# A change to a kernel

A Trainium2 kernel in raw Bass. Each change is traced through the code before it is run; then its result is given, and at the end why.

## The inputs

From the reference program:

~~~python
kernel_name = 'mk_gnn_ffn_d1_gnn_r32_9ae4b2'
~~~

The reference program's inputs, by name, type and shape:

~~~text
x: float32 [3125, 256]
src: int32 [50000]
dst: int32 [50000]
L0_gnn_Wq: float32 [256, 256]
L0_gnn_Wk: float32 [256, 256]
L0_gnn_Wv: float32 [256, 256]
L0_gnn_O_w: float32 [256, 256]
L0_gnn_O_b: float32 [256]
L0_gnn_ln1_w: float32 [256]
L0_gnn_ln1_b: float32 [256]
L0_gnn_f1_w: float32 [256, 512]
L0_gnn_f1_b: float32 [512]
L0_gnn_f2_w: float32 [512, 256]
L0_gnn_f2_b: float32 [256]
L0_gnn_ln2_w: float32 [256]
L0_gnn_ln2_b: float32 [256]
L0_gnn_gru_w_ih: float32 [256, 768]
L0_gnn_gru_w_hh: float32 [256, 768]
L0_gnn_gru_b_ih: float32 [768]
L0_gnn_gru_b_hh: float32 [768]
L0_ffn_Wg: float32 [256, 8]
L0_ffn_bg: float32 [8]
L0_ffn_bias: float32 [8]
L0_ffn_W1: float32 [8, 256, 512]
L0_ffn_b1: float32 [8, 512]
L0_ffn_W2: float32 [8, 512, 256]
L0_ffn_b2: float32 [8, 256]
~~~

## The kernel

This version passes the check below. Parts that the changes do not touch are left out, as marked.

~~~python
import concourse.bass as bass
from concourse import mybir
from contextlib import ExitStack
def gnn_moe_layer(nc, x, src, dst, Wq, Wk, Wv, O_w, O_b, ln1_w, ln1_b, f1_w, f1_b, f2_w, f2_b,
                  ln2_w, ln2_b, w_ih, w_hh, b_ih, b_hh, Wg, bg, gbias, W1, b1, W2, b2, out):
    f32, f16, i32, u32 = mybir.dt.float32, mybir.dt.float16, mybir.dt.int32, mybir.dt.uint32
    ALU, ACT, AX = mybir.AluOpType, mybir.ActivationFunctionType, mybir.AxisListType.X
    ds = bass.ds
    N, D = x.shape
    C = D // 128
    H, DH = 8, 32
    HG = 128 // DH
    G = H // HG
    QB = 448
    NB = -(-N // QB)
    NP = NB * QB
    T = 4
    NT = QB // T
    E = src.shape[0]
    EK = 4
    EG = -(-E // (EK * 128))
    ELAST = E - (EG - 1) * EK * 128
    RING = 8
    NTT = NB * T
    FAR = 1000000
    SPLIT = 512
    F = f1_w.shape[1]
    FT = F // 128
    NE, FE = W1.shape[0], W1.shape[2]
    ET = FE // 128
    SCALE = float(DH) ** -0.5
    EPS = 1e-5
    LAST = N - (NB - 1) * QB
    LROWS = LAST - (T - 1) * NT
    x1_rows = nc.dram_tensor("x1_rows", (NP, D), f32, kind="Internal").ap()
    x1_split = nc.dram_tensor("x1_split", (NP, 2 * D), f16, kind="Internal").ap()
    ctx = ExitStack()
    with ctx:
        def sb(name, shape, dt=f32):
            return ctx.enter_context(nc.sbuf_tensor(name, shape, dt))
        def sem(name):
            return ctx.enter_context(nc.semaphore(name))
        WB = sb("WB", [128, NE * C * FE + NE * ET * D])
# ... lines 44 to 49 left out
        qkv = WB[0:NT, o:o + 2 * 3 * D].rearrange("p (r w) -> p r w", r=2)
        o += 2 * 3 * D
        prod = WB[0:NT, o:o + H * H * DH]
        o += H * H * DH
        scores = WB[0:NT, o:o + H * H]
# ... lines 55 to 57 left out
        WU = C * FE
# ... lines 59 to 61 left out
        RB = sb("RB", [128, RING * EK * 2 * D], f16)
        x1s = RB[0:NT, 0:NTT * 2 * D].rearrange("p (i w d) -> p i w d", i=NTT, w=2)
        WQKV = sb("WQKV", [128, C * 3 * D])
        wqkv = WQKV[:, :].rearrange("p (c w) -> p c w", c=C)
        vecs = WQKV[0:NT, :].rearrange("p (v d) -> p v d", v=6)
# ... lines 67 to 73 left out
        bhh = sb("bhh", [128, 3 * C])
        brz = sb("brz", [128, 2 * C])
        b1s = sb("b1s", [128, NE, ET])
        b2s = sb("b2s", [NE, D])
        Wgs = sb("Wgs", [128, C, NE])
        gb = sb("gb", [NT, 2, NE])
        hT = sb("hT", [128, C, QB])
        yT = [sb(f"yT{l}", [128, 2 * C * QB], f16) for l in range(2)]
        HD = sb("HD", [128, 2 * ET * QB])
        hid16 = HD[:, :].bitcast(f16).rearrange("p (r l f n) -> p r l f n", r=2, l=2, f=ET)
        relu32 = sb("relu32", [128, ET, QB])
        x1 = [HD[0:NT, r * T * D:(r + 1) * T * D].rearrange("p (t d) -> p t d", t=T) for r in range(2)]
        h = sb("h", [NT, T, D])
        acc = sb("acc", [NT, 2 * T * D])
        xd = sb("xd", [NT, T, D])
        x1b = sb("x1b", [NT, T, D])
        gates = sb("gates", [128, 4 * C * QB])
        rT, zT, nT, uT = (gates[:, i * C * QB:(i + 1) * C * QB].rearrange("p (c n) -> p c n", c=C) for i in range(4))
        fh = gates[:, 0:FT * QB].rearrange("p (f n) -> p f n", f=FT)
        attT = nT
        STAGES = 3
        stage = [gates[:, r * WU:(r + 1) * WU] for r in range(STAGES)]
        edge_i = gates[0:EG, 0:2 * EK * 128].bitcast(i32).rearrange("p (w e) -> p w e", w=2)
        edge_f = gates[0:EG, 2 * EK * 128:4 * EK * 128].rearrange("p (w e) -> p w e", w=2)
        ident = sb("ident", [128, 128])
        mean_var = sb("mean_var", [NT, NTT, 2])
        rstd = sb("rstd", [NT, NTT])
        stats = sb("stats", [NT, T, 6])
        halfneg = sb("halfneg", [NT, T])
# ... lines 103 to 119 left out
        before = sb("before", [NTT, NTT])
# ... lines 121 to 133 left out
        combT = sb("combT", [NE, QB])
        iota8 = sb("iota8", [NT, NE])
        dmv = sb("dmv", [NT, T, 2])
        dsd = sb("dsd", [NT, T])
        drs = sb("drs", [NT, T])
        pair = [ctx.enter_context(nc.psum_tensor(f"pair{i}", [128, 2, 512], f32)) for i in range(4)]
        bank = [pair[i // 2][:, i % 2, :] for i in range(8)]
        def by_nodes(p):
            return pair[p][0:NT, :, :].rearrange("p a (u d) -> p (a u) d", u=2)
        S = {}
        for name in ("w_in x_in0 x_in1 x_in2 x_in3 x_in4 x_in5 x_in6 consts pad_set edges_in edges_f edges_tr tables "
                     "hit_done hit_tr rng_done rng_tr ranges "
                     "st_done mv_done pool_ve rstd_done ln_done tr_done tr_act proj qkv_done sc_done ex_done x1_done x1_hi x1_lo x1_stored0 x1_stored1 x1_out chain "
                     "idx_in rows_ready gath0 gath1 gath2 gath3 gath4 gath5 gath6 gath7 onehot_set row_used agg att "
                     "dw_in d_small dw_prep stage_in0 stage_in1 stage_in2 w_hi w_lo "
                     "d_x x1b_in d_hT d_hTe d_ho d_mv d_sd d_h d_f1 d_fT d_f2 d_g1 d_g2 d_tr d_u d_w d_n d_gT d_gn d_x2 d_y d_lg "
                     "d_dd d_ex d_comb d_cT d_cTe d_b2 d_acc0 d_yl d_h1 d_he d_lo d_ye d_acc d_out0 d_out1").split():
            S[name] = sem(name)
        WS = 256.0
        CREDIT = RING * EK
        block = ctx.enter_context(nc.Block())
        def col(t, c, w=1):
            return t[:, c:c + w] if isinstance(c, int) else t[:, ds(c, w)]
        def half(t, b, size):
            return t[:, (b % 2) * size:(b % 2 + 1) * size] if isinstance(b, int) else t[:, ds((b % 2) * size, size)]
        def acc_of(b):
            return half(acc, b, T * D).rearrange("p (t d) -> p t d", t=T)
        def yT_of(l, b):
            return half(yT[l], b, C * QB).rearrange("p (c n) -> p c n", c=C)
        def groups_of(eng, i):
            first = eng.value_load(col(ranges, i), min_val=0, max_val=EG - 1)
            count = eng.value_load(col(ranges, NTT + i), min_val=1, max_val=EG)
            done = eng.value_load(col(ranges, 2 * NTT + i), min_val=0, max_val=(NTT - 1) * EG)
            return first, count, done
        def group(first, n):
            return nc.s_assert_within(first + n, 0, EG - 1, skip_runtime_bounds_check_because="a tile's groups end with the last group")
        @block.sync
        def _(sp):
# ... lines 172 to 195 left out
            for b in range(NB):
                sp.wait_ge(S["x1_done"], T * (b + 1))
                sp.dma_start(x1_rows[b * QB:(b + 1) * QB, :].rearrange("(t p) d -> p t d", p=NT), x1[b % 2]).then_inc(S[f"x1_stored{b % 2}"], 16)
                sp.wait_ge(S["x1_lo"], T * (b + 1))
                sp.dma_start(x1_split[b * QB:(b + 1) * QB, :].rearrange("(t p) d -> p t d", p=NT), x1s[:, b * T:(b + 1) * T, :, :].rearrange("p t w d -> p t (w d)")).then_inc(S["x1_out"], 16)
            for v, a in enumerate((O_b, ln1_w, ln1_b, f2_b, ln2_w, ln2_b)):
                sp.dma_start(vecs[:, v, :], a.partition_broadcast(NT)).then_inc(S["dw_in"], 16)
            sp.wait_ge(S["x1_stored0"], 16 * (NB - NB // 2))
            sp.wait_ge(S["x1_out"], 16 * NB)
            sp.dma_start(xd[:, :, :], x[0:QB, :].rearrange("(t p) d -> p t d", p=NT)).then_inc(S["d_x"], 16)
            sp.dma_start(x1b[:, :, :], x1_rows[0:QB, :].rearrange("(t p) d -> p t d", p=NT)).then_inc(S["x1b_in"], 16)
            sp.wait_ge(S["tables"], 2)
            sp.wait_ge(S["ranges"], 1)
# ... lines 209 to 216 left out
            def load_indices(u, g):
                sp.wait_ge(S["rows_ready"], u + 1)
                sp.wait_ge(S["idx_in"], u * 16 + 16)
                sp.dma_start(idx[:, ds((u % RING) * EK, EK)], src_tab[:, ds(g * EK, EK)]).then_inc(S["idx_in"], 16)
# ... lines 221 to 229 left out
            sp.wait_ge(S["d_out0"], 16 * (NB + 1))
        @block.gpsimd
        def _(pool):
            nc.gpsimd.memset(halfneg[:, :], -0.5).then_inc(S["consts"], 1)
            nc.gpsimd.memset(ident[:, :], 0.0).then_inc(S["consts"], 1)
            nc.gpsimd.memset(before[:, :], 1.0).then_inc(S["consts"], 1)
            nc.gpsimd.memset(eps_t[:, :], EPS).then_inc(S["consts"], 1)
            pool.wait_ge(S["consts"], 4)
            nc.gpsimd.affine_select(out=ident[:, :], in_=ident[:, :], compare_op=ALU.not_equal, fill=1.0, base=0,
                                    pattern=[[-1, 128]], channel_multiplier=1).then_inc(S["consts"], 1)
            nc.gpsimd.affine_select(out=before[:, :], in_=before[:, :], compare_op=ALU.is_gt, fill=0.0, base=0,
                                    pattern=[[1, NTT]], channel_multiplier=-1).then_inc(S["consts"], 1)
            for to, step, base in ((iota8, 1, 0), (lane, 1, 0), (tile_neg, -NT, 0), (tile_lo, NT, 0), (group_no, 1, -EG)):
                nc.gpsimd.iota(to[:, :], pattern=[[step, to.shape[1]]], base=base, channel_multiplier=0,
                               allow_small_or_imprecise_dtypes=True).then_inc(S["consts"], 1)
            for b in range(NB):
                pool.wait_ge(S["mv_done"], T * (b + 1))
                nc.gpsimd.tensor_scalar(ve[:, :], mean_var[:, T * b:T * b + T, 1], EPS, None, ALU.add).then_inc(S["pool_ve"], 1)
                pool.wait_ge(S["pool_ve"], b + 1)
                nc.gpsimd.tensor_tensor(rstd[:, T * b:T * b + T], ve[:, :], halfneg[:, :], ALU.pow).then_inc(S["rstd_done"], 1)
            pool.nop().then_inc(S["rows_ready"], RING)
            pool.wait_ge(S["rstd_done"], NB)
            pool.wait_ge(S["ranges"], 1)
            pool.wait_ge(S["x1_out"], 16 * NB)
            _, count, done = groups_of(pool, NTT - 1)
            rounds = (done + count + (RING - 1)) // RING
            def gathers(m):
                for place in range(RING):
                    u = m * RING + place
                    pool.wait_ge(S["idx_in"], u * 16 + 32)
                    pool.wait_ge(S["row_used"], u * EK + EK)
                    pool.nop(nofuse=True)
                    for k in range(EK):
                        at = (place * EK + k) * 2 * D
                        pool.indirect_dma_start(RB[:, at:at + 2 * D], None, x1_split,
                                                bass.IndirectOffsetOnAxis(ap=idx[:, place * EK + k:place * EK + k + 1], axis=0)).then_inc(S[f"gath{place}"], 16)
                    if place > 0:
                        pool.wait_ge(S[f"gath{place - 1}"], m * (EK * 16) + EK * 16)
                        pool.nop().then_inc(S["rows_ready"], 1)
                    elif not isinstance(m, int):
                        pool.wait_ge(S[f"gath{RING - 1}"], m * (EK * 16))
                        pool.nop().then_inc(S["rows_ready"], 1)
            gathers(0)
            with pool.Fori(0, rounds - 1) as m:
                gathers(m + 1)
            pool.wait_ge(S[f"gath{RING - 1}"], rounds * (EK * 16))
            pool.nop().then_inc(S["rows_ready"], 1)
        @block.scalar
        def _(act):
            def high_part(i):
                act.wait_ge(S["x1_done"], i + 1)
                nc.scalar.copy(x1s[:, i, 0, :], x1[i // T % 2][:, i % T, :]).then_inc(S["x1_hi"], 1)
            def heads(i):
                act.wait_ge(S["sc_done"], i + 1)
                nc.scalar.activation(probs[:, i % 2, :], shifted_s[:, i % 2, :], ACT.Exp, scale=SCALE).then_inc(S["ex_done"], 1)
            for b in range(NB):
                act.wait_ge(S["tr_done"], b + 1)
                if b >= 2:
                    act.wait_ge(S["proj"], T * (b - 1))
                nc.scalar.copy(xnT[:, b % 2, :, :], pair[b % 2][:, :, 0:QB]).then_inc(S["tr_act"], 1)
                for t in range(T):
                    i = T * b + t
                    act.wait_ge(S["proj"], i + 1)
                    if i >= 2:
                        act.wait_ge(S["x1_done"], i - 1)
                    nc.scalar.copy(qkv[:, i % 2, :], pair[2 + i % 2][0:NT, :, :].rearrange("p a n -> p (a n)")[:, 0:3 * D]).then_inc(S["qkv_done"], 1)
                    if i >= 2:
                        high_part(i - 2)
# ... lines 298 to 301 left out
            high_part(NTT - 1)
            act.wait_ge(S["x1_lo"], NTT)
            for j in range(2 * NE):
                act.wait_ge(S[f"stage_in{j % STAGES}"], 16 * (j // STAGES + 1))
# ... lines 306 to 308 left out
            def turned(b, n, to):
                act.wait_ge(S["d_hT"], b * 4 + (n + 1))
                nc.scalar.copy(to, pair[3][:, :, 0:QB]).then_inc(S["d_hTe"], 1)
            def deviation(b, n):
                act.wait_ge(S["d_mv"], b * 3 + (n + 1))
                nc.scalar.activation(dsd[:, :], dmv[:, :, 1], ACT.Sqrt, bias=eps_t[:, 0:1]).then_inc(S["d_sd"], 1)
            def ffn(b):
                act.wait_ge(S["d_f1"], b + 1)
                for f in range(FT):
                    nc.scalar.activation(fh[:, f, :], bank[4 + f][:, 0:QB], ACT.Relu, bias=f1b[:, f:f + 1]).then_inc(S["d_fT"], 1)
            def gate_r(b):
                act.wait_ge(S["d_g1"], b + 1)
                for m in range(C):
                    nc.scalar.activation(rT[:, m, :], pair[2][:, m, 0:QB], ACT.Tanh, bias=brz[:, m:m + 1], scale=0.5).then_inc(S["d_tr"], 1)
            def gate_z(b):
                act.wait_ge(S["d_g2"], b + 1)
                for m in range(C):
                    nc.scalar.activation(zT[:, m, :], pair[2][:, m, 0:QB], ACT.Tanh, bias=brz[:, C + m:C + m + 1], scale=0.5).then_inc(S["d_tr"], 1)
            def gate_n(b):
                act.wait_ge(S["d_w"], b + 1)
                for m in range(C):
                    nc.scalar.activation(nT[:, m, :], uT[:, m, :], ACT.Tanh, bias=bih[:, 2 * C + m:2 * C + m + 1]).then_inc(S["d_n"], 1)
            def y_turned(b):
                act.wait_ge(S["d_hT"], b * 4 + 4)
                nc.scalar.copy(hT[:, :, :], pair[3][:, :, 0:QB])
                nc.scalar.copy(yT_of(0, b), pair[3][:, :, 0:QB]).then_inc(S["d_hTe"], 1)
            def top_exp(b):
                act.wait_ge(S["d_dd"], b + 1)
                nc.scalar.activation(eg[:, :], gap[:, :], ACT.Exp).then_inc(S["d_ex"], 1)
            def comb_turned(b):
                act.wait_ge(S["d_cT"], b + 1)
                nc.scalar.copy(combT[:, :], bank[7][0:NE, 0:QB]).then_inc(S["d_cTe"], 1)
            def relu(b, e):
                for f in range(ET):
                    act.wait_ge(S["d_h1"], b * (NE * ET) + (e * ET + f + 1))
                    if e >= 2 and f == 0:
                        act.wait_ge(S["d_ye"], b * NE + (e - 1))
                    if not (isinstance(b, int) and b == 0 and e == 0):
                        act.wait_ge(S["d_lo"], b * (NE * ET) + ((e - 1) * ET + f + 1))
                    nc.scalar.activation(relu32[:, f, :], bank[f % 2][:, 0:QB], ACT.Relu, bias=b1s[:, e, f:f + 1], scale=1.0 / WS)
                    nc.scalar.activation(hid16[:, e % 2, 0, f, :], bank[f % 2][:, 0:QB], ACT.Relu, bias=b1s[:, e, f:f + 1], scale=1.0 / WS).then_inc(S["d_he"], 1)
            def load_x(b):
                act.wait_ge(S["d_acc0"], b)
                if isinstance(b, int):
                    full = QB if b < NB - 1 else (T - 1) * NT
                    act.dma_start(xd[:, 0:full // NT, :], x[b * QB:b * QB + full, :].rearrange("(t p) d -> p t d", p=NT)).then_inc(S["d_x"], 16)
                    if b == NB - 1:
                        act.dma_start(xd[0:LROWS, T - 1, :], x[b * QB + full:N, :]).then_inc(S["d_x"], 16)
                else:
                    act.dma_start(xd[:, :, :], x[ds(b * QB, QB), :].rearrange("(t p) d -> p t d", p=NT)).then_inc(S["d_x"], 16)
            def load_x1(b):
                act.wait_ge(S["att"], b * 2)
                part = x1_rows[b * QB:(b + 1) * QB, :] if isinstance(b, int) else x1_rows[ds(b * QB, QB), :]
                act.dma_start(x1b[:, :, :], part.rearrange("(t p) d -> p t d", p=NT)).then_inc(S["x1b_in"], 16)
            def store(b):
                act.wait_ge(S["d_acc"], b * NE + NE)
                if isinstance(b, int) and b == NB - 1:
                    full = (T - 1) * NT
                    act.dma_start(out[b * QB:b * QB + full, :].rearrange("(t p) d -> p t d", p=NT), acc_of(b)[:, 0:T - 1, :]).then_inc(S["d_out0"], 16)
                    act.dma_start(out[b * QB + full:N, :], acc_of(b)[0:LROWS, T - 1, :]).then_inc(S["d_out0"], 16)
                else:
                    part = out[b * QB:(b + 1) * QB, :] if isinstance(b, int) else out[ds(b * QB, QB), :]
                    act.dma_start(part.rearrange("(t p) d -> p t d", p=NT), acc_of(b)).then_inc(S["d_out0"], 16)
            def both(x, b, a):
                more = b is not None
                def R(e):
                    if x is not None:
                        relu(x, e)
# ... lines 377 to 420 left out
        def _(dve):
            nlink = [0]
            def link(ins):
                nlink[0] += 1
                ins.then_inc(S["chain"], 1)
                dve.wait_ge(S["chain"], nlink[0])
            nc.vector.memset(edge_i[:, 0, :], 0).then_inc(S["pad_set"], 1)
            nc.vector.memset(edge_i[:, 1, :], FAR).then_inc(S["pad_set"], 1)
            nc.vector.memset(x_in[:, NB - 1, T - 1, :], 0.0).then_inc(S["pad_set"], 1)
            nc.vector.memset(zrow[:, :], 0.0).then_inc(S["pad_set"], 1)
            def low_part(i):
                dve.wait_ge(S["x1_hi"], i + 1)
                nc.vector.tensor_tensor(x1s[:, i, 1, :], x1[i // T % 2][:, i % T, :], x1s[:, i, 0, :], ALU.subtract).then_inc(S["x1_lo"], 1)
            def heads_scores(i):
                r = i % 2
                dve.wait_ge(S["qkv_done"], i + 1)
                q_ = qkv[:, r, 0:D].rearrange("p (h d) -> p h d", h=H).unsqueeze(2).to_broadcast([NT, H, H, DH])
                k_ = qkv[:, r, D:2 * D].rearrange("p (g d) -> p g d", g=H).unsqueeze(1).to_broadcast([NT, H, H, DH])
                link(nc.vector.tensor_tensor(prod.rearrange("p (h g d) -> p h g d", h=H, g=H), q_, k_, ALU.mult))
                link(nc.vector.tensor_reduce(scores, prod.rearrange("p (a d) -> p a d", d=DH), AX, ALU.add))
                link(nc.vector.tensor_reduce(hmax, scores.rearrange("p (h g) -> p h g", h=H), AX, ALU.max))
                nc.vector.tensor_tensor(shifted_s[:, r, :].rearrange("p (h g) -> p h g", h=H), scores.rearrange("p (h g) -> p h g", h=H),
                                        hmax.unsqueeze(2).to_broadcast([NT, H, H]), ALU.subtract).then_inc(S["sc_done"], 1)
            def heads_out(i):
                r = i % 2
                pr = probs[:, r, :].rearrange("p (h g) -> p h g", h=H)
                dve.wait_ge(S["ex_done"], i + 1)
                link(nc.vector.tensor_reduce(hsum, pr, AX, ALU.add))
                link(nc.vector.reciprocal(hinv, hsum))
                link(nc.vector.tensor_tensor(pr, pr, hinv.unsqueeze(2).to_broadcast([NT, H, H]), ALU.mult))
                v_ = qkv[:, r, 2 * D:3 * D].rearrange("p (g d) -> p d g", g=H)
                for h_ in range(H):
                    ins = nc.vector.tensor_tensor(prod.rearrange("p (h d g) -> p h d g", h=H, g=H)[:, h_, :, :], v_,
                                                  pr[:, h_:h_ + 1, :].to_broadcast([NT, DH, H]), ALU.mult)
                link(ins)
                if i % T == 0 and i >= 2 * T:
                    dve.wait_ge(S[f"x1_stored{i // T % 2}"], 16 * (i // T // 2))
                nc.vector.tensor_reduce(x1[i // T % 2][:, i % T, :], prod.rearrange("p (a g) -> p a g", g=H), AX, ALU.add).then_inc(S["x1_done"], 1)
                dve.wait_ge(S["x1_done"], i + 1)
                if i >= 1:
                    low_part(i - 1)
            def ln_block(b):
                r = b % 2
                dve.wait_ge(S[f"x_in{b}"], 32 if b == NB - 1 else 16)
                for t in range(T):
                    nc.vector.bn_stats(stats[:, t, :], x_in[:, b, t, :]).then_inc(S["st_done"], 1)
                dve.wait_ge(S["st_done"], T * (b + 1))
                for t in range(T):
                    nc.vector.bn_aggr(mean_var[:, T * b + t, :], stats[:, t, :]).then_inc(S["mv_done"], 1)
                dve.wait_ge(S["mv_done"], T * (b + 1))
                if b >= 2:
                    dve.wait_ge(S["tr_done"], b - 1)
                dve.wait_ge(S["rstd_done"], b + 1)
                for t in range(T):
                    i = T * b + t
                    nc.vector.tensor_scalar(x_ln[:, r, t, :], x_in[:, b, t, :], mean_var[:, i, 0:1], rstd[:, i:i + 1],
                                            ALU.subtract, ALU.mult).then_inc(S["ln_done"], 1)
            def edge_tables():
                dve.wait_ge(S["edges_in"], 64)
# ... lines 480 to 485 left out
                link(nc.vector.tensor_scalar(not_above[:, :], tile_lo[0:EG, :], dmax[:, 0:1], None, ALU.is_le))
                nc.vector.scalar_tensor_tensor(hit[:, :], tile_lo[0:EG, :], dmin[:, 0:1], not_above[:, :], ALU.is_ge, ALU.mult).then_inc(S["hit_done"], 1)
                dve.wait_ge(S["edges_tr"], 2)
                nc.vector.tensor_copy(src_tab[:, :].rearrange("q (p k) -> q p k", k=EK), bank[6][:, 0:EK * EG].rearrange("q (k p) -> q p k", k=EK)).then_inc(S["tables"], 1)
# ... lines 490 to 496 left out
                link(nc.vector.scalar_tensor_tensor(rng[:, 1:2], rng[:, 0:1], 1.0, rng[:, 1:2], ALU.add, ALU.max))
                nc.vector.tensor_tensor(rng[:, 2:3], rng[:, 1:2], rng[:, 0:1], ALU.subtract).then_inc(S["rng_done"], 1)
                dve.wait_ge(S["rng_tr"], 1)
                nc.vector.tensor_copy(ranges[:, :], bank[5][0:1, 0:3 * NTT]).then_inc(S["ranges"], 1)
# ... lines 501 to 512 left out
            for j in range(2 * NE):
                dve.wait_ge(S["w_hi"], j + 1)
                part = wsplit[:, j % 2, :, j // 2 * WU:(j // 2 + 1) * WU]
                nc.vector.scalar_tensor_tensor(part[:, 1, :], stage[j % STAGES], WS, part[:, 0, :], ALU.mult, ALU.subtract).then_inc(S["w_lo"], 1)
            dve.wait_ge(S["dw_in"], 16 * 11)
            dve.wait_ge(S["d_small"], 16 * 8)
            nc.vector.tensor_tensor(Wih[:, :, 0:2 * D], Wih[:, :, 0:2 * D], Whh[:, :, 0:2 * D], ALU.add).then_inc(S["dw_prep"], 1)
            nc.vector.tensor_tensor(gb[:, 0, :], gb[:, 0, :], gb[:, 1, :], ALU.add).then_inc(S["dw_prep"], 1)
            link(nc.vector.tensor_tensor(brz[:, :], bih[:, 0:2 * C], bhh[:, 0:2 * C], ALU.add))
            nc.vector.tensor_scalar(brz[:, :], brz[:, :], 0.5, None, ALU.mult).then_inc(S["dw_prep"], 1)
            dve.wait_ge(S["dw_prep"], 3)
            dve.wait_ge(S["tables"], 2)
            dve.wait_ge(S["ranges"], 1)
            d_base = nlink[0]
            D_LINKS = 26
            def edges(i):
                first, count, done = groups_of(dve, i)
                with dve.Fori(0, count) as n:
                    u = done + n
                    for k in range(EK):
                        dve.wait_ge(S["row_used"], u * EK + (CREDIT - EK + k + 1))
                        nc.vector.tensor_scalar(onehot[k][:, :], lane[:, :], dst_tab[:, ds(group(first, n) * EK + k, 1)], col(tile_neg, i),
                                                ALU.subtract, ALU.is_equal).then_inc(S["onehot_set"], 1)
            def attend(b, half_):
                if half_ == 0:
                    dve.wait_ge(S["x1b_in"], b * 16 + 16)
                dve.wait_ge(S["agg"], b * T + (2 * half_ + 2))
                ts = slice(2 * half_, 2 * half_ + 2)
                nc.vector.tensor_tensor(h[:, ts, :], x1b[:, ts, :], by_nodes(2)[:, ts, :], ALU.mult).then_inc(S["att"], 1)
            cnt = [0]
            def dl(b, ins):
                cnt[0] += 1
                ins.then_inc(S["chain"], 1)
                dve.wait_ge(S["chain"], b * D_LINKS + (d_base + cnt[0]))
            def bc(v):
                return vecs[:, v:v + 1, :].to_broadcast([NT, T, D])
            s0 = by_nodes(2)
            s1 = by_nodes(3)
            def ln(b, n, src_, dst_):
                for t in range(T):
                    last = nc.vector.bn_stats(stats[:, t, :], src_[:, t, :])
                dl(b, last)
                dve.nop(nofuse=True)
                for t in range(T):
                    last = nc.vector.bn_aggr(dmv[:, t, :], stats[:, t, :])
                last.then_inc(S["d_mv"], 1)
                dve.wait_ge(S["d_sd"], b * 3 + (n + 1))
                dl(b, nc.vector.reciprocal(drs[:, :], dsd[:, :]))
                for t in range(T):
                    last = nc.vector.tensor_scalar(dst_[:, t, :], src_[:, t, :], dmv[:, t, 0:1], drs[:, t:t + 1], ALU.subtract, ALU.mult)
                return last
            def norm1(b):
                dve.wait_ge(S["d_x"], b * 16 + (32 if isinstance(b, int) and b == NB - 1 else 16))
                dve.wait_ge(S["d_ho"], b + 1)
                mvb = mean_var[:, :, :].rearrange("p i v -> p (i v)")
                for t in range(T):
                    last = nc.vector.tensor_scalar(h[:, t, :], xd[:, t, :], col(mvb, b * (2 * T) + 2 * t), col(rstd, b * T + t), ALU.subtract, ALU.mult)
                dl(b, last)
                dl(b, nc.vector.tensor_tensor(h[:, :, :], h[:, :, :], s0, ALU.add))
                dl(b, nc.vector.tensor_tensor(h[:, :, :], h[:, :, :], bc(0), ALU.add))
                dl(b, ln(b, 0, h, h))
                dl(b, nc.vector.tensor_tensor(h[:, :, :], h[:, :, :], bc(1), ALU.mult))
                nc.vector.tensor_tensor(h[:, :, :], h[:, :, :], bc(2), ALU.add).then_inc(S["d_h"], 1)
                dve.wait_ge(S["d_h"], b * 2 + 1)
            def norm2(b):
                dve.wait_ge(S["d_f2"], b + 1)
                dl(b, nc.vector.tensor_tensor(h[:, :, :], h[:, :, :], s0, ALU.add))
                dl(b, nc.vector.tensor_tensor(h[:, :, :], h[:, :, :], bc(3), ALU.add))
                dl(b, ln(b, 1, h, h))
                dl(b, nc.vector.tensor_tensor(h[:, :, :], h[:, :, :], bc(4), ALU.mult))
                nc.vector.tensor_tensor(h[:, :, :], h[:, :, :], bc(5), ALU.add).then_inc(S["d_h"], 1)
            def gru_r(b):
                dve.wait_ge(S["d_g1"], b + 1)
                for m in range(C):
                    last = nc.vector.tensor_scalar(uT[:, m, :], pair[3][:, m, 0:QB], bhh[:, 2 * C + m:2 * C + m + 1], None, ALU.add)
                last.then_inc(S["d_u"], 1)
                dve.wait_ge(S["d_u"], b + 1)
                dve.wait_ge(S["d_tr"], b * 4 + 2)
                dl(b, nc.vector.scalar_tensor_tensor(uT, rT, 1.0, uT, ALU.add, ALU.mult))
            def gru_out(b):
                dve.wait_ge(S["d_g2"], b + 1)
                nc.vector.scalar_tensor_tensor(uT, uT, 0.5, pair[3][:, :, 0:QB], ALU.mult, ALU.add).then_inc(S["d_w"], 1)
                dve.wait_ge(S["d_n"], b * 2 + 2)
                dl(b, nc.vector.tensor_tensor(uT, hT[:, :, :], nT, ALU.subtract))
                dve.wait_ge(S["d_tr"], b * 4 + 4)
                dl(b, nc.vector.scalar_tensor_tensor(uT, zT, 1.0, uT, ALU.add, ALU.mult))
                nc.vector.scalar_tensor_tensor(uT, uT, 0.5, nT, ALU.mult, ALU.add).then_inc(S["d_gT"], 1)
            def residual(b):
                dve.wait_ge(S["d_gn"], b + 1)
                nc.vector.tensor_tensor(xd[:, :, :], xd[:, :, :], s0, ALU.add).then_inc(S["d_x2"], 1)
                dve.wait_ge(S["d_x2"], b + 1)
                ln(b, 2, xd, h).then_inc(S["d_y"], 1)
            def top2(b):
                dve.wait_ge(S["d_lg"], b + 1)
                dl(b, nc.vector.tensor_tensor(lg[:, :, :], bank[6][0:NT, 0:T * NE].rearrange("p (t e) -> p t e", t=T), gb[:, 0:1, :].to_broadcast([NT, T, NE]), ALU.add))
                dve.nop(nofuse=True)
                for t in range(T):
                    last = nc.vector.max(top[:, t, :], lg[:, t, :])
                dl(b, last)
                dve.nop(nofuse=True)
                for t in range(T):
                    last = nc.vector.max_index(topi[:, t, :], top[:, t, :], lg[:, t, :])
                dl(b, last)
                nc.vector.tensor_tensor(gap[:, :], top[:, :, 1], top[:, :, 0], ALU.subtract).then_inc(S["d_dd"], 1)
                dl(b, nc.vector.tensor_copy(topf[:, :, :], topi[:, :, 0:2]))
                for j in range(2):
                    last = nc.vector.tensor_tensor(oh[:, j, :, :], iota8[:, :].unsqueeze(1).to_broadcast([NT, T, NE]),
                                                   topf[:, :, j:j + 1].to_broadcast([NT, T, NE]), ALU.is_equal)
                dve.wait_ge(S["d_ex"], b + 1)
                dl(b, nc.vector.tensor_scalar(w1[:, :], eg[:, :], 1.0, None, ALU.add))
                dl(b, nc.vector.reciprocal(w1[:, :], w1[:, :]))
                dl(b, nc.vector.tensor_tensor(w2[:, :], eg[:, :], w1[:, :], ALU.mult))
                for j, w in enumerate((w1, w2)):
                    last = nc.vector.tensor_tensor(oh[:, j, :, :], oh[:, j, :, :], w[:, :].unsqueeze(2).to_broadcast([NT, T, NE]), ALU.mult)
                dl(b, last)
                nc.vector.tensor_tensor(comb[:, :, :], oh[:, 0, :, :], oh[:, 1, :, :], ALU.add).then_inc(S["d_comb"], 1)
                dve.wait_ge(S["d_comb"], b * 2 + 1)
                nc.vector.tensor_scalar(half(comb_ring, b, T * NE).rearrange("p (t e) -> p t e", t=T), comb[:, :, :], 1.0 / WS, None, ALU.mult).then_inc(S["d_comb"], 1)
            def y_low(b):
                dve.wait_ge(S["d_hTe"], b * 4 + 4)
                nc.vector.tensor_tensor(yT_of(1, b), pair[3][:, :, 0:QB], yT_of(0, b), ALU.subtract).then_inc(S["d_yl"], 1)
            def hidden_low(b, e):
                for f in range(ET):
                    dve.wait_ge(S["d_he"], b * (NE * ET) + (e * ET + f + 1))
                    nc.vector.tensor_tensor(hid16[:, e % 2, 1, f, :], relu32[:, f, :], hid16[:, e % 2, 0, f, :], ALU.subtract).then_inc(S["d_lo"], 1)
            def biases(b):
                dve.wait_ge(S["d_b2"], b + 1)
                if not isinstance(b, int) or b >= 2:
                    dve.wait_ge(S["d_out0"], b * 16 - 16)
                    dve.nop(nofuse=True)
                nc.vector.tensor_tensor(acc_of(b), xd[:, :, :], s1, ALU.add).then_inc(S["d_acc0"], 1)
            def combine(b, e):
                if e == 0:
                    dve.wait_ge(S["d_acc0"], b + 1)
                dve.wait_ge(S["d_ye"], b * NE + (e + 1))
                to = acc_of(b)
                for t in range(T):
                    w = comb_ring[:, (b % 2) * (T * NE) + t * NE + e:(b % 2) * (T * NE) + t * NE + e + 1] if isinstance(b, int) else comb_ring[:, ds((b % 2) * (T * NE) + (t * NE + e), 1)]
                    last = nc.vector.scalar_tensor_tensor(to[:, t, :], by_nodes(1)[:, t, :], w, to[:, t, :], ALU.mult, ALU.add)
                last.then_inc(S["d_acc"], 1)
                dve.wait_ge(S["d_acc"], b * NE + (e + 1))
            def both(x, b, a):
                cnt[0] = 0
                def A(e):
                    if x is not None:
                        combine(x, e)
                def L(e):
                    if x is not None:
                        hidden_low(x, e)
                def P(stage_):
                    if b is not None:
                        stage_(b)
                L(0)
                L(1)
                P(norm1)
                A(0)
                L(2)
                A(1)
                L(3)
                P(norm2)
                A(2)
                L(4)
                A(3)
                P(gru_r)
                L(5)
                P(gru_out)
                A(4)
                L(6)
                P(residual)
                A(5)
# ... lines 683 to 707 left out
        def _(pe):
# ... lines 709 to 722 left out
            for b in range(NB):
                if b == 0:
                    edge_tables()
                pe.wait_ge(S["ln_done"], T * (b + 1))
                if b >= 2:
                    pe.wait_ge(S["tr_act"], b - 1)
                for c in range(C):
                    for t in range(T):
                        last = nc.tensor.transpose(bank[2 * (b % 2) + c][:, t * NT:(t + 1) * NT], x_ln[:, b % 2, t, c * 128:(c + 1) * 128], ident[0:NT, 0:NT])
                last.then_inc(S["tr_done"], 1)
                pe.wait_ge(S["w_in"], 48)
                pe.wait_ge(S["tables"], 2)
                pe.wait_ge(S["ranges"], 1)
                pe.wait_ge(S["tr_act"], b + 1)
                for t in range(T):
                    i = T * b + t
                    if i >= 2:
                        pe.wait_ge(S["qkv_done"], i - 1)
                    for lo, hi in ((0, SPLIT), (SPLIT, 3 * D)):
                        for c in range(C):
                            last = nc.tensor.matmul(pair[2 + i % 2][0:NT, lo // SPLIT, 0:hi - lo], xnT[:, b % 2, c, t * NT:(t + 1) * NT], wqkv[:, c, lo:hi],
                                                    start=(c == 0), stop=(c == C - 1))
                    last.then_inc(S["proj"], 1)
            pe.nop().then_inc(S["row_used"], CREDIT)
            pe.wait_ge(S["dw_prep"], 3)
            pe.wait_ge(S["qkv_done"], NTT)
            pe.wait_ge(S["pad_set"], 4)
            def edges(i, t):
                first, count, done = groups_of(pe, i)
                to = by_nodes(2)[:, t, :]
                nc.tensor.matmul(to, zrow[:, 0:NT], zrow[:, :], start=True, stop=False)
                with pe.Fori(0, count) as n:
                    u = done + n
                    for k in range(EK):
                        if k == 0:
                            pe.wait_ge(S["rows_ready"], u + (RING + 1))
                        pe.wait_ge(S["onehot_set"], u * EK + (k + 1))
                        for w in range(2):
                            last = nc.tensor.matmul(to, onehot[k][:, :], RB[:, ds((u % RING) * (EK * 2 * D) + (2 * k + w) * D, D)], start=False, stop=False)
                        last.then_inc(S["row_used"], 1)
                nc.tensor.matmul(to, zrow[:, 0:NT], zrow[:, :], start=False, stop=True).then_inc(S["agg"], 1)
            s0 = by_nodes(2)
            s1 = by_nodes(3)
            def by_rows(dst_, lhsT, rhs, steps, done):
                for t in range(T):
                    for c in range(steps):
                        last = nc.tensor.matmul(dst_[:, t, :], lhsT[:, c, t * NT:(t + 1) * NT], rhs[:, c, :], start=(c == 0), stop=(c == steps - 1))
                last.then_inc(S[done], 1)
            def by_features(to, w, lo, rhs):
                for c in range(C):
                    last = nc.tensor.matmul(to[:, 0:QB], w[:, c, lo:lo + 128], rhs[:, c, :], start=(c == 0), stop=(c == C - 1))
                return last
            def turned():
                for c in range(C):
                    for t in range(T):
                        last = nc.tensor.transpose(pair[3][:, c, t * NT:(t + 1) * NT], h[:, t, c * 128:(c + 1) * 128], ident[0:NT, 0:NT])
                last.then_inc(S["d_hT"], 1)
            def att_turned(b):
                pe.wait_ge(S["att"], b * 2 + 2)
                if not (isinstance(b, int) and b == 0):
                    pe.wait_ge(S["d_acc0"], b)
                turned()
            def project(b):
                pe.wait_ge(S["d_hTe"], b * 4 + 1)
                by_rows(s0, attT, Ow, C, "d_ho")
            def h_turned(b, n):
                pe.wait_ge(S["d_h"], b * 2 + n)
                turned()
            def ffn_up(b):
                pe.wait_ge(S["d_hTe"], b * 4 + 2)
                for f in range(FT):
                    last = by_features(bank[4 + f], F1, f * 128, hT)
                last.then_inc(S["d_f1"], 1)
            def ffn_down(b):
                pe.wait_ge(S["d_fT"], b * FT + FT)
                by_rows(s0, fh, F2, FT, "d_f2")
            def gru_r(b):
                pe.wait_ge(S["d_hTe"], b * 4 + 3)
                for m in range(C):
                    by_features(bank[4 + m], Wih, m * 128, hT)
                for m in range(C):
                    last = by_features(bank[6 + m], Whh, (2 * C + m) * 128, hT)
                last.then_inc(S["d_g1"], 1)
            def gru_z(b):
                pe.wait_ge(S["d_tr"], b * 4 + 2)
                for m in range(C):
                    by_features(bank[4 + m], Wih, (C + m) * 128, hT)
                pe.wait_ge(S["d_u"], b + 1)
                for m in range(C):
                    last = by_features(bank[6 + m], Wih, (2 * C + m) * 128, hT)
                last.then_inc(S["d_g2"], 1)
            def gru_turned(b):
                pe.wait_ge(S["d_gT"], b + 1)
                for t in range(T):
                    for c in range(C):
                        last = nc.tensor.transpose(s0[:, t, c * 128:(c + 1) * 128], uT[:, c, t * NT:(t + 1) * NT], ident[:, :])
                last.then_inc(S["d_gn"], 1)
            def y_turned(b):
                pe.wait_ge(S["d_y"], b + 1)
                turned()
            def gate(b):
                pe.wait_ge(S["d_hTe"], b * 4 + 4)
                pe.wait_ge(S["d_yl"], b + 1)
                for t in range(T):
                    for c in range(C):
                        last = nc.tensor.matmul(bank[6][0:NT, t * NE:(t + 1) * NE], hT[:, c, t * NT:(t + 1) * NT], Wgs[:, c, :], start=(c == 0), stop=(c == C - 1))
                last.then_inc(S["d_lg"], 1)
            def comb_turned(b):
                pe.wait_ge(S["d_comb"], b * 2 + 2)
                for t in range(T):
                    last = nc.tensor.transpose(bank[7][0:NE, t * NT:(t + 1) * NT], comb[:, t, :], ident[0:NT, 0:NT])
                last.then_inc(S["d_cT"], 1)
            def out_biases(b):
                pe.wait_ge(S["d_cTe"], b + 1)
                for t in range(T):
                    last = nc.tensor.matmul(s1[:, t, :], combT[:, t * NT:(t + 1) * NT], b2s[:, :], start=True, stop=True)
                last.then_inc(S["d_b2"], 1)
            PARTS = ((0, 0), (0, 1), (1, 0))
            def up(b, e):
                for f in range(ET):
                    if f >= 2 or e >= 1:
                        pe.wait_ge(S["d_he"], b * (NE * ET) + (e * ET + f - 1))
                    for n, (wl, yl) in enumerate(PARTS):
                        for c in range(C):
                            last = nc.tensor.matmul(bank[f % 2][:, 0:QB], W1s[wl][:, e, c, f * 128:(f + 1) * 128], yT_of(yl, b)[:, c, :],
                                                    start=(n == 0 and c == 0), stop=(n == len(PARTS) - 1 and c == C - 1))
                    last.then_inc(S["d_h1"], 1)
            def down(b, e):
                pe.wait_ge(S["d_lo"], b * (NE * ET) + (e + 1) * ET)
                if not (e == 0 and isinstance(b, int) and b == 0):
                    pe.wait_ge(S["d_acc"], b * NE + e)
                for t in range(T):
                    for n, (hl, wl) in enumerate(PARTS):
                        for f in range(ET):
                            last = nc.tensor.matmul(by_nodes(1)[:, t, :], hid16[:, e % 2, hl, f, t * NT:(t + 1) * NT], W2s[wl][:, e, f, :],
                                                    start=(n == 0 and f == 0), stop=(n == len(PARTS) - 1 and f == ET - 1))
                last.then_inc(S["d_ye"], 1)
            def both(x, b, a):
                def U(e):
                    if x is not None:
                        up(x, e)
                def D_(e):
                    if x is not None:
                        down(x, e)
                def P(stage, *args):
                    if b is not None:
                        stage(b, *args)
                def G(t):
                    if a is not None:
                        edges(a * T + t, t)
# ... lines 873 to 913 left out
_INS = ['x', 'src', 'dst'] + ['L0_gnn_' + n for n in ('Wq', 'Wk', 'Wv', 'O_w', 'O_b', 'ln1_w', 'ln1_b', 'f1_w', 'f1_b', 'f2_w', 'f2_b',
        'ln2_w', 'ln2_b', 'gru_w_ih', 'gru_w_hh', 'gru_b_ih', 'gru_b_hh')] + ['L0_ffn_' + n for n in ('Wg', 'bg', 'bias', 'W1', 'b1', 'W2', 'b2')]
def kernel(**inputs):
# ... lines 917 to 922 left out
    for name in _INS:
        a = _np.ascontiguousarray(inputs[name])
        arrays[f"in_{name}_dram"] = a
        args.append(nc.dram_tensor(f"in_{name}_dram", a.shape, _mybir.dt.from_np(a.dtype), kind="ExternalInput").ap())
    args.append(nc.dram_tensor("out_0_dram", inputs["x"].shape, _mybir.dt.float32, kind="ExternalOutput").ap())
# ... lines 928 to 931 left out
~~~

## The check

Each version is built for the chip and then run in the instruction-level simulator with its race detector on. The run must end, and the outputs must be finite and agree with the reference within bounds. A version can fail by a data race, a semaphore race, a deadlock, NaN or inf, wrong values, a read of memory that it has not written, or a refusal by the build. The simulator fills memory that was never written with NaN and refuses most reads of bytes that still belong to an earlier tile.

## Change 1, to the kernel above

~~~diff
--- before.py
+++ after.py
@@ -83,10 +83,13 @@
         hid16 = HD[:, :].bitcast(f16).rearrange("p (r l f n) -> p r l f n", r=2, l=2, f=ET)
         relu32 = sb("relu32", [128, ET, QB])
         x1 = [HD[0:NT, r * T * D:(r + 1) * T * D].rearrange("p (t d) -> p t d", t=T) for r in range(2)]
+        xo = sb("xo", [NT, T, D])
         h = sb("h", [NT, T, D])
         acc = sb("acc", [NT, 2 * T * D])
-        xd = sb("xd", [NT, T, D])
-        x1b = sb("x1b", [NT, T, D])
+        xd_x1b = sb("xd_x1b", [NT, 2 * T * D])
+        xd = xd_x1b[:, 0:T * D].rearrange("p (t d) -> p t d", t=T)
+        x1b = xd_x1b[:, T * D:].rearrange("p (t d) -> p t d", t=T)
+        qk = [a[:, :].rearrange("p (h g d) -> p h g d", h=H, g=H) for a in (acc, xd_x1b)]
         gates = sb("gates", [128, 4 * C * QB])
         rT, zT, nT, uT = (gates[:, i * C * QB:(i + 1) * C * QB].rearrange("p (c n) -> p c n", c=C) for i in range(4))
         fh = gates[:, 0:FT * QB].rearrange("p (f n) -> p f n", f=FT)
@@ -143,7 +146,7 @@
         S = {}
         for name in ("w_in x_in0 x_in1 x_in2 x_in3 x_in4 x_in5 x_in6 consts pad_set edges_in edges_f edges_tr tables "
                      "hit_done hit_tr rng_done rng_tr ranges "
-                     "st_done mv_done pool_ve rstd_done ln_done tr_done tr_act proj qkv_done sc_done ex_done x1_done x1_hi x1_lo x1_stored0 x1_stored1 x1_out chain "
+                     "st_done mv_done pool_ve rstd_done ln_done tr_done tr_act proj qkv_done qk_done qk_used sc_done ex_done x1_done x1_hi x1_lo x1_stored0 x1_stored1 x1_out chain "
                      "idx_in rows_ready gath0 gath1 gath2 gath3 gath4 gath5 gath6 gath7 onehot_set row_used agg att "
                      "dw_in d_small dw_prep stage_in0 stage_in1 stage_in2 w_hi w_lo "
                      "d_x x1b_in d_hT d_hTe d_ho d_mv d_sd d_h d_f1 d_fT d_f2 d_g1 d_g2 d_tr d_u d_w d_n d_gT d_gn d_x2 d_y d_lg "
@@ -242,11 +245,23 @@
             for to, step, base in ((iota8, 1, 0), (lane, 1, 0), (tile_neg, -NT, 0), (tile_lo, NT, 0), (group_no, 1, -EG)):
                 nc.gpsimd.iota(to[:, :], pattern=[[step, to.shape[1]]], base=base, channel_multiplier=0,
                                allow_small_or_imprecise_dtypes=True).then_inc(S["consts"], 1)
-            for b in range(NB):
+            def deviations(b):
                 pool.wait_ge(S["mv_done"], T * (b + 1))
                 nc.gpsimd.tensor_scalar(ve[:, :], mean_var[:, T * b:T * b + T, 1], EPS, None, ALU.add).then_inc(S["pool_ve"], 1)
                 pool.wait_ge(S["pool_ve"], b + 1)
                 nc.gpsimd.tensor_tensor(rstd[:, T * b:T * b + T], ve[:, :], halfneg[:, :], ALU.pow).then_inc(S["rstd_done"], 1)
+            deviations(0)
+            deviations(1)
+            for i in range(NTT):
+                r = i % 2
+                pool.wait_ge(S["qkv_done"], i + 1)
+                if i >= 2:
+                    pool.wait_ge(S["qk_used"], i - 1)
+                q_ = qkv[:, r, 0:D].rearrange("p (h d) -> p h d", h=H).unsqueeze(2).to_broadcast([NT, H, H, DH])
+                k_ = qkv[:, r, D:2 * D].rearrange("p (g d) -> p g d", g=H).unsqueeze(1).to_broadcast([NT, H, H, DH])
+                nc.gpsimd.tensor_tensor(qk[r], q_, k_, ALU.mult).then_inc(S["qk_done"], 1)
+                if i % T == 0 and i > 0 and i // T + 1 < NB:
+                    deviations(i // T + 1)
             pool.nop().then_inc(S["rows_ready"], RING)
             pool.wait_ge(S["rstd_done"], NB)
             pool.wait_ge(S["ranges"], 1)
@@ -433,11 +448,11 @@
                 nc.vector.tensor_tensor(x1s[:, i, 1, :], x1[i // T % 2][:, i % T, :], x1s[:, i, 0, :], ALU.subtract).then_inc(S["x1_lo"], 1)
             def heads_scores(i):
                 r = i % 2
-                dve.wait_ge(S["qkv_done"], i + 1)
-                q_ = qkv[:, r, 0:D].rearrange("p (h d) -> p h d", h=H).unsqueeze(2).to_broadcast([NT, H, H, DH])
-                k_ = qkv[:, r, D:2 * D].rearrange("p (g d) -> p g d", g=H).unsqueeze(1).to_broadcast([NT, H, H, DH])
-                link(nc.vector.tensor_tensor(prod.rearrange("p (h g d) -> p h g d", h=H, g=H), q_, k_, ALU.mult))
-                link(nc.vector.tensor_reduce(scores, prod.rearrange("p (a d) -> p a d", d=DH), AX, ALU.add))
+                dve.wait_ge(S["qk_done"], i + 1)
+                if i >= 1:
+                    dve.wait_ge(S["sc_done"], i)
+                nc.vector.tensor_reduce(scores.rearrange("p (h g) -> p h g", h=H), qk[r], AX, ALU.add).then_inc(S["qk_used"], 1)
+                dve.wait_ge(S["qk_used"], i + 1)
                 link(nc.vector.tensor_reduce(hmax, scores.rearrange("p (h g) -> p h g", h=H), AX, ALU.max))
                 nc.vector.tensor_tensor(shifted_s[:, r, :].rearrange("p (h g) -> p h g", h=H), scores.rearrange("p (h g) -> p h g", h=H),
                                         hmax.unsqueeze(2).to_broadcast([NT, H, H]), ALU.subtract).then_inc(S["sc_done"], 1)
@@ -449,10 +464,8 @@
                 link(nc.vector.reciprocal(hinv, hsum))
                 link(nc.vector.tensor_tensor(pr, pr, hinv.unsqueeze(2).to_broadcast([NT, H, H]), ALU.mult))
                 v_ = qkv[:, r, 2 * D:3 * D].rearrange("p (g d) -> p d g", g=H)
-                for h_ in range(H):
-                    ins = nc.vector.tensor_tensor(prod.rearrange("p (h d g) -> p h d g", h=H, g=H)[:, h_, :, :], v_,
-                                                  pr[:, h_:h_ + 1, :].to_broadcast([NT, DH, H]), ALU.mult)
-                link(ins)
+                link(nc.vector.tensor_tensor(prod.rearrange("p (h d g) -> p h d g", h=H, g=H), v_.unsqueeze(1).to_broadcast([NT, H, DH, H]),
+                                             pr.unsqueeze(2).to_broadcast([NT, H, DH, H]), ALU.mult))
                 if i % T == 0 and i >= 2 * T:
                     dve.wait_ge(S[f"x1_stored{i // T % 2}"], 16 * (i // T // 2))
                 nc.vector.tensor_reduce(x1[i // T % 2][:, i % T, :], prod.rearrange("p (a g) -> p a g", g=H), AX, ALU.add).then_inc(S["x1_done"], 1)
@@ -524,7 +537,7 @@
             dve.wait_ge(S["tables"], 2)
             dve.wait_ge(S["ranges"], 1)
             d_base = nlink[0]
-            D_LINKS = 26
+            D_LINKS = 22
             def edges(i):
                 first, count, done = groups_of(dve, i)
                 with dve.Fori(0, count) as n:
@@ -548,7 +561,7 @@
                 return vecs[:, v:v + 1, :].to_broadcast([NT, T, D])
             s0 = by_nodes(2)
             s1 = by_nodes(3)
-            def ln(b, n, src_, dst_):
+            def moments(b, n, src_):
                 for t in range(T):
                     last = nc.vector.bn_stats(stats[:, t, :], src_[:, t, :])
                 dl(b, last)
@@ -556,31 +569,35 @@
                 for t in range(T):
                     last = nc.vector.bn_aggr(dmv[:, t, :], stats[:, t, :])
                 last.then_inc(S["d_mv"], 1)
+                dve.wait_ge(S["d_mv"], b * 3 + (n + 1))
+            def weighted_norm(b, n, w):
+                moments(b, n, h)
+                for t in range(T):
+                    last = nc.vector.scalar_tensor_tensor(h[:, t, :], h[:, t, :], dmv[:, t, 0:1], vecs[:, w, :], ALU.subtract, ALU.mult)
                 dve.wait_ge(S["d_sd"], b * 3 + (n + 1))
                 dl(b, nc.vector.reciprocal(drs[:, :], dsd[:, :]))
                 for t in range(T):
-                    last = nc.vector.tensor_scalar(dst_[:, t, :], src_[:, t, :], dmv[:, t, 0:1], drs[:, t:t + 1], ALU.subtract, ALU.mult)
-                return last
+                    last = nc.vector.scalar_tensor_tensor(h[:, t, :], h[:, t, :], drs[:, t:t + 1], vecs[:, w + 1, :], ALU.mult, ALU.add)
+                last.then_inc(S["d_h"], 1)
+                dve.wait_ge(S["d_h"], b * 2 + (n + 1))
+            def norm_x(b):
+                dve.wait_ge(S["d_x"], b * 16 + (32 if isinstance(b, int) and b == NB - 1 else 16))
+                mvb = mean_var[:, :, :].rearrange("p i v -> p (i v)")
+                for t in range(T):
+                    last = nc.vector.tensor_scalar(xo[:, t, :], xd[:, t, :], col(mvb, b * (2 * T) + 2 * t), col(rstd, b * T + t), ALU.subtract, ALU.mult)
+                dl(b, last)
+                dl(b, nc.vector.tensor_tensor(xo[:, :, :], xo[:, :, :], bc(0), ALU.add))
             def norm1(b):
-                dve.wait_ge(S["d_x"], b * 16 + (32 if isinstance(b, int) and b == NB - 1 else 16))
                 dve.wait_ge(S["d_ho"], b + 1)
-                mvb = mean_var[:, :, :].rearrange("p i v -> p (i v)")
-                for t in range(T):
-                    last = nc.vector.tensor_scalar(h[:, t, :], xd[:, t, :], col(mvb, b * (2 * T) + 2 * t), col(rstd, b * T + t), ALU.subtract, ALU.mult)
-                dl(b, last)
-                dl(b, nc.vector.tensor_tensor(h[:, :, :], h[:, :, :], s0, ALU.add))
-                dl(b, nc.vector.tensor_tensor(h[:, :, :], h[:, :, :], bc(0), ALU.add))
-                dl(b, ln(b, 0, h, h))
-                dl(b, nc.vector.tensor_tensor(h[:, :, :], h[:, :, :], bc(1), ALU.mult))
-                nc.vector.tensor_tensor(h[:, :, :], h[:, :, :], bc(2), ALU.add).then_inc(S["d_h"], 1)
-                dve.wait_ge(S["d_h"], b * 2 + 1)
+                dl(b, nc.vector.tensor_tensor(h[:, :, :], xo[:, :, :], s0, ALU.add))
+                weighted_norm(b, 0, 1)
+            def add_bias2(b):
+                dve.wait_ge(S["d_hT"], b * 4 + 2)
+                dl(b, nc.vector.tensor_tensor(h[:, :, :], h[:, :, :], bc(3), ALU.add))
             def norm2(b):
                 dve.wait_ge(S["d_f2"], b + 1)
                 dl(b, nc.vector.tensor_tensor(h[:, :, :], h[:, :, :], s0, ALU.add))
-                dl(b, nc.vector.tensor_tensor(h[:, :, :], h[:, :, :], bc(3), ALU.add))
-                dl(b, ln(b, 1, h, h))
-                dl(b, nc.vector.tensor_tensor(h[:, :, :], h[:, :, :], bc(4), ALU.mult))
-                nc.vector.tensor_tensor(h[:, :, :], h[:, :, :], bc(5), ALU.add).then_inc(S["d_h"], 1)
+                weighted_norm(b, 1, 4)
             def gru_r(b):
                 dve.wait_ge(S["d_g1"], b + 1)
                 for m in range(C):
@@ -601,7 +618,12 @@
                 dve.wait_ge(S["d_gn"], b + 1)
                 nc.vector.tensor_tensor(xd[:, :, :], xd[:, :, :], s0, ALU.add).then_inc(S["d_x2"], 1)
                 dve.wait_ge(S["d_x2"], b + 1)
-                ln(b, 2, xd, h).then_inc(S["d_y"], 1)
+                moments(b, 2, xd)
+                dve.wait_ge(S["d_sd"], b * 3 + 3)
+                dl(b, nc.vector.reciprocal(drs[:, :], dsd[:, :]))
+                for t in range(T):
+                    last = nc.vector.tensor_scalar(h[:, t, :], xd[:, t, :], dmv[:, t, 0:1], drs[:, t:t + 1], ALU.subtract, ALU.mult)
+                last.then_inc(S["d_y"], 1)
             def top2(b):
                 dve.wait_ge(S["d_lg"], b + 1)
                 dl(b, nc.vector.tensor_tensor(lg[:, :, :], bank[6][0:NT, 0:T * NE].rearrange("p (t e) -> p t e", t=T), gb[:, 0:1, :].to_broadcast([NT, T, NE]), ALU.add))
@@ -663,10 +685,12 @@
                     if b is not None:
                         stage_(b)
                 L(0)
+                P(norm_x)
                 L(1)
                 P(norm1)
                 A(0)
                 L(2)
+                P(add_bias2)
                 A(1)
                 L(3)
                 P(norm2)
~~~

### Trace

1. The hunks in order.
 - SBUF: a new `xo`; `xd` and `x1b` become halves of `xd_x1b`; `qk` views `acc` and `xd_x1b` as [NT, 8, 8, 32].
 - Semaphores `qk_done` and `qk_used` are added.
 - Pool: `deviations(b)` is split out, and a loop over 28 tiles forms the q·k products into `qk[r]`.
 - `heads_scores`: it reduces `qk[r]` into `scores`; the product into `prod` and two links go.
 - `heads_out`: eight products become one 4-D product.
 - `D_LINKS` goes from 26 to 22.
 - `ln` becomes `moments` and `weighted_norm`; `norm_x` and `add_bias2` are new; `norm1`, `norm2` and `residual` are rewritten.
 - `both` on the Vector queue calls `norm_x` after `L(0)` and `add_bias2` after `L(2)`.

2. Shapes. D = 256 follows from H·DH, so `acc` holds 2·4·256 = 2048 floats and `qk` needs 8·8·32 = 2048. `xd` is floats 0 to 1023 and `x1b` 1024 to 2047. All begin at partition 0. The GpSimd product has SBUF operands only; the Trainium skill page on GPSIMD bars PSUM there, and none is used. `q_` steps (32, 0, 1) and `k_` steps (0, 32, 1) are the patterns that were given to the Vector engine. The reduce takes [NT, 8, 8, 32] along the last axis to [NT, 8, 8], which matches `scores`.

3. Could the Pool overwrite `qk[r]` under its reader? At i = 0 and 1 there is no earlier user among the printed lines. At i = 2 it waits `qk_used` >= 1, raised by the reduce of tile 0; at i = 14, >= 13; at i = 27, >= 26, the reduce of tile 25. The reader waits `qk_done` >= i + 1. Both directions are closed.

4. Could ACT overwrite `qkv[i % 2]` while the Pool still reads it? ACT waits `x1_done` >= i - 1. That increment belongs to `heads_out(i-2)`, which waits `ex_done`, thus `sc_done`, thus the Vector wait on `qk_done` for tile i - 2. The Pool's read ended before that. For i = 2: `x1_done` 1 implies `qk_done` 1.

5. `scores` and `hmax` have one slot. The removed links ordered product, reduce and max; `dve.wait_ge(S["qk_used"], i + 1)` now separates reduce from max, and `dve.wait_ge(S["sc_done"], i)` keeps the reduce behind the previous subtract. `shifted_s[:, r, :]` was guarded through `qkv_done`; the Pool waits `qkv_done` before raising `qk_done`, so that order carries over.

6. Aliased loads. Does SP's load of `xd` and `x1b` meet late products in `qk[1]`? SP first waits `x1_out` >= 16·7 = 112, the full total of all seven stores. The last store was issued after `x1_lo` >= 28, raised by the Vector engine after `x1_done` 28, itself after the reduce of tile 27. All products and their reads are over. `acc` is next written by `biases`, on the Vector queue, later still.

7. `heads_out`: `prod[h, d, g]` = v[g, d]·pr[h, g], as in the eight pieces; three free dims per operand. The reader of the old `prod` is finished by the `x1_done` wait, and the `link` covers the new one.

8. Pool order. `deviations(0)` and `(1)` run first. Then, after products 4, 8, 12, 16 and 20, come `deviations` 2, 3, 4, 5 and 6; i = 24 gives 7 < 7, false. All seven are formed and `rstd_done` reaches NB. Can it deadlock? `deviations(1)` needs `mv_done` 8, so `ln_block(1)` must precede `heads_scores(0)` on the Vector queue. `deviations(2)` needs product 4, hence `qkv_done` 5, `x1_done` 3 and `qk_used` 3, so `ln_block(2)` must follow `heads_out(2)`. The calls stand in left-out lines 501 to 512. A loop that starts block b with `ln_block(b+1)`, with heads one tile behind, satisfies both; this stays open without evidence against it. `ve` keeps its guard, since `ln_block` waits `rstd_done` before the next `mv_done`.

9. Link count. Old: norm1 7, norm2 6, gru_r 1, gru_out 2, residual 2, top2 8, total 26, which agrees with the old constant. New: norm_x 2, norm1 1 + 2, add_bias2 1, norm2 1 + 2, gru_r 1, gru_out 2, residual 2, top2 8, total 22. `d_base` follows `nlink[0]` by itself, so the dropped links in the heads do not disturb it.

10. `weighted_norm`. After `d_mv` is waited, h becomes (h - mean)·w in place; then `reciprocal` carries a `dl`. VectorE is strict FIFO by the Trainium skill's TensorE page, but its VectorE page warns that same-engine read-after-write needs a semaphore. The `dl` wait stands after the four products and before h and `drs` are read again, so one wait serves both. `d_h` is raised once per norm: 2b + 1, 2b + 2, as `h_turned` expects. Weights 1, 2 and 4, 5 match the old bc indices; the algebra is equal up to rounding.

11. `dmv` and `dsd`: ACT's `deviation` reads `dmv` while the Vector engine only reads it too. The next `bn_aggr` follows a `d_sd` wait, and the next ACT write of `dsd` follows a later `d_mv`, after the linked reciprocal. `residual` waits `d_mv` 3b + 3 and `d_sd` 3b + 3.

12. `add_bias2` overwrites h. Does PE still read it? `d_hT` reaches 4b + 1 for attention, 4b + 2 for the first normalised turn; the wait on 4b + 2 covers that read. `norm2` then adds `s0` after `d_f2`. The new wait sits before `A(1)`; a stall would require PE to place `h_turned(b, 1)` after `down(x, 2)`, which waits `d_acc` from `A(1)`. That order is left out; the turn depends only on `norm1`, already issued.

13. `norm_x` reads `xd` behind `d_x` (16, then 16b + 16, and 16b + 32 at the end) and writes `xo`; its previous reader, `norm1` of the block before, was linked. ACT's `load_x` waits `d_acc0` >= b, raised in the previous round. A cycle would arise with `load_x` behind `R(2)`, which needs `L(1)`; its position is left out. `norm1` reads `xo` after the `dl`. `residual` still finds raw x in `xd`, since only `xo` was changed.

14. Space: one new buffer, 4 KiB per partition; the total cannot be formed from the printed lines.

15. Weighing. No printed line yields an unordered access, a wrong count or a changed value. The riskiest new access is the Pool's product into `xd_x1b`, closed by SP's wait on `x1_out` >= 16·NB and by `qk_used`. The remaining doubt is the place of `ln_block`, `load_x` and `h_turned` in hidden lines, a possible deadlock, and the space. The forecast is a pass.

Verdict before the run: it passes the check (chance of passing: 80 in 100).

### Result

The version passed the check.

## Why change 1 passed

A near version failed with a data race:

~~~text
RaceCondition: Single-core race (core 0)
WRITE(WB) without proper synchronization with prior op READ(WB) which is DVE instruction #47, but this WRITE is only synchronized with DVE instructions through #46.
Prior Instruction I-2185 : DVE TensorTensor wait:S[chain]>=8 out=[dt.float32@WB_set+14784:[[16384, 112], [1, 64]]] in=[dt.float32@WB_set+14592:[[16384, 112], [1, 64]], dt.float32@WB_set+14912:[[16384, 112], [1, 8], [0, 8]]] op=AluOpType.subtract  update:S[sc_done]++1
[cut]
~~~

From that version to this one:

~~~diff
--- before.py
+++ after.py
@@ -450,4 +450,6 @@
                 r = i % 2
                 dve.wait_ge(S["qk_done"], i + 1)
+                if i >= 1:
+                    dve.wait_ge(S["sc_done"], i)
                 nc.vector.tensor_reduce(scores.rearrange("p (h g) -> p h g", h=H), qk[r], AX, ALU.add).then_inc(S["qk_used"], 1)
                 dve.wait_ge(S["qk_used"], i + 1)
~~~

The risk is the single `scores` slot. In the kernel before the change, `link(nc.vector.tensor_tensor(prod...))` followed the earlier tile's subtract on the Vector queue, so its `chain` wait put the next reduce into `scores` behind that subtract. The change moves the product to the Pool and removes that link. For tile 1, `dve.wait_ge(S["qk_done"], i + 1)` tells nothing about the subtract: the Pool may finish tile 1's product while the subtract of tile 0 is still open.

The near version's message names the prior READ: the subtract that reads `WB_set+14592` and raises `sc_done`. Its write is cut. It is likely the next tile's `nc.vector.tensor_reduce(scores...)`, since the two versions differ only in the wait before it. The Vector wait there reached #46, `hmax`'s reduce likely, and the subtract is #47. The added `dve.wait_ge(S["sc_done"], i)` waits for exactly that increment, for i >= 1.

The rule comes from the message: Vector program order alone does not order a write after an earlier Vector read of the same bytes. The VectorE page measures only stale read-after-write on one engine; whether the chip would err in this write-after-read case is not run. The Pool's products stay behind their readers through `qk_used`.

The trace in hindsight. The forecast was right. Step 5 decided it: it quoted `dve.wait_ge(S["sc_done"], i)` and said it "keeps the reduce behind the previous subtract", the pair that the near version's message points to. It did not name the old product's link as the former guard of that pair.

Steps 8, 12, 13 and 14 rested on left-out lines: the places of `ln_block`, `h_turned` and `load_x`, and the space total. The simulator pass settles that no deadlock and no space refusal arose there.

To carry over. When work moves from one engine to another and its completion wait goes with it, list every earlier access on the old engine which that wait also covered, a single-slot buffer rewritten by the next tile above all.
